# A change to a kernel

A Trainium2 kernel in Tile for eight cores. Each change is traced through the code before it is run; then its result is given, and at the end why.

## The reference

~~~python
import numpy as np
import jax
import jax.numpy as jnp
def _softmax(x, axis=-1):
    return jax.nn.softmax(x, axis=axis)
def _gelu(x):
    return jax.nn.gelu(x, approximate=True)
def _silu(x):
    return jax.nn.silu(x)
def _sigmoid(x):
    return jax.nn.sigmoid(x)
def _layernorm(x, axis=-1, eps=1e-5):
    m = jnp.mean(x, axis=axis, keepdims=True)
    v = jnp.var(x, axis=axis, keepdims=True)
    return (x - m) / jnp.sqrt(v + eps)
def _scatter_add(tgt, idx, src, axis=0):
    return tgt.at[idx].add(src)
def _segment_sum(src, seg, n):
    return jax.ops.segment_sum(src, seg, n)
kernel_name = 'mk_conv_preact_d1_conv_nhwc256_5d8b51'
def setup_float32(seed: int = 0):
    np.random.seed(seed)
    _w = jnp.asarray
    def _rec_inputs():
        import jax
        import jax.numpy as jnp
        _gk = jax.random.key(0)
        x = -0.0003929 + 0.9999 * jax.random.normal(jax.random.fold_in(_gk, 1), (2, 128, 256, 256), jnp.float32)
        return x
    x = _rec_inputs()
    def _L0_conv_setup():
        import jax, jax.numpy as jnp
        import numpy as np
        NUM_HEADS = 4
        key = jax.random.key(0)
        ks = jax.random.split(key, 5)
        B, T, F, C = (2, 128, 256, 256)
        s = 1.0 / np.sqrt(C)
        return {'x': jax.random.normal(ks[0], (B, T, F, C), jnp.float32), 'w_in': jax.random.normal(ks[1], (3 * C, C), jnp.float32) * s, 'b_in': jax.random.normal(ks[2], (3 * C,), jnp.float32) * 0.01, 'w_out': jax.random.normal(ks[3], (C, C), jnp.float32) * s, 'b_out': jax.random.normal(ks[4], (C,), jnp.float32) * 0.01, 'band': 16}
    _L0_conv_all = _L0_conv_setup()
    _L0_conv_in = {k: v for k, v in _L0_conv_all.items() if k in ('w_in', 'b_in', 'w_out', 'b_out', )}
    del _L0_conv_all
    return {
        "x": x,
        "L0_conv_w_in": _L0_conv_in["w_in"],
        "L0_conv_b_in": _L0_conv_in["b_in"],
        "L0_conv_w_out": _L0_conv_in["w_out"],
        "L0_conv_b_out": _L0_conv_in["b_out"],
    }
def reference_float32(x, L0_conv_w_in, L0_conv_b_in, L0_conv_w_out, L0_conv_b_out):
    import jax
    import jax.numpy as jnp
    def _L0_conv_ref(x, w_in, b_in, w_out, b_out, band):
        import jax, jax.numpy as jnp
        import numpy as np
        NUM_HEADS = 4
        B, T, F, C = x.shape
        H = NUM_HEADS
        D = C // H
        x2 = x.reshape(B * T, F, C)
        qkv = x2 @ w_in.T + b_in
        q, k, v = jnp.split(qkv, 3, axis=-1)
        def heads(t):
            return t.reshape(B * T, F, H, D).transpose(0, 2, 1, 3)
        q, k, v = (heads(q), heads(k), heads(v))
        scores = jnp.einsum('bhid,bhjd->bhij', q, k) / jnp.sqrt(jnp.asarray(D, x.dtype))
        i = jnp.arange(F)[:, None]
        j = jnp.arange(F)[None, :]
        keep = jnp.abs(i - j) <= band
        scores = jnp.where(keep, scores, -jnp.inf)
        attn = jax.nn.softmax(scores, axis=-1)
        out = jnp.einsum('bhij,bhjd->bhid', attn, v)
        out = out.transpose(0, 2, 1, 3).reshape(B * T, F, C)
        y = out @ w_out.T + b_out
        return y.reshape(B, T, F, C)
    def _gn(v, G=32, eps=1e-5):
        B_, H_, W_, C_ = v.shape
        g = v.reshape(B_, H_, W_, G, C_ // G)
        m = jnp.mean(g, axis=(1, 2, 4), keepdims=True)
        s = jnp.var(g, axis=(1, 2, 4), keepdims=True)
        return ((g - m) / jnp.sqrt(s + eps)).reshape(v.shape)
    def _ln_c(v, eps=1e-6):
        m = jnp.mean(v, axis=-1, keepdims=True)
        s = jnp.var(v, axis=-1, keepdims=True)
        return (v - m) / jnp.sqrt(s + eps)
    def _ln_t(v, eps=1e-5):
        m = jnp.mean(v, axis=-1, keepdims=True)
        s = jnp.var(v, axis=-1, keepdims=True)
        return (v - m) / jnp.sqrt(s + eps)
    def _to_tokens(v):
        B_, H_, W_, C_ = v.shape
        return v.reshape(B_, H_ * W_, C_)
    def _from_tokens(t, like):
        return t.reshape(like.shape)
    x = x + _L0_conv_ref(_gn(x), L0_conv_w_in, L0_conv_b_in, L0_conv_w_out, L0_conv_b_out, 16)
    return x
_drawn_inputs = setup_float32
def setup_float32(seed=0):
    import zlib
    import numpy as np
    out = dict(_drawn_inputs(seed))
    spreads = {}
    factors = {'L0_conv_b_in': 4.876, 'L0_conv_b_out': 6.043}
    for name, (base, spread) in spreads.items():
        noise = np.random.default_rng([zlib.crc32(name.encode()), seed]).standard_normal(out[name].shape)
        drawn = base * np.exp(spread * noise) if base else spread * noise
        out[name] = jnp.asarray(drawn.astype(out[name].dtype))
    for name, factor in factors.items():
        out[name] = (out[name] * factor).astype(out[name].dtype)
    return out
def setup_inputs():
    return {k: jnp.asarray(v).astype(jnp.bfloat16) for k, v in setup_float32(0).items()}
def reference(**inputs):
    out = reference_float32(**{k: v.astype(jnp.float32) for k, v in inputs.items()})
    return jax.tree.map(lambda v: v.astype(jnp.bfloat16), out)
~~~

## The kernel

This version passes the check below.

~~~python
from contextlib import ExitStack
import ml_dtypes
import numpy as np
from concourse import bass, mybir
from concourse.libnrt import get_dma_mask_from_physical, logical_to_physical_core_id
BF = mybir.dt.bfloat16
F32 = mybir.dt.float32
I32 = mybir.dt.int32
ALU = mybir.AluOpType
ACTF = mybir.ActivationFunctionType
AX = mybir.AxisListType
ENG = mybir.EngineType
GROUPS = [list(range(8))]
NP = 16
D = 6
I0 = [max(0, 64 * jb - 16) for jb in range(4)]
I1 = [min(256, 64 * jb + 80) for jb in range(4)]
OFF = [0, 80, 176, 272]
W = 352
F = 10
PEXP = 71
REXP = 67
LN2 = 0.6931471805599453
VS = 2.0 ** -69
WS = 2.0 ** -69
UPV = 2.0 ** 69
def input_shard_spec():
    return {"x": ("core_a", ("core_b", "hbm"), None, None)}
def _caps():
    i = np.arange(256)
    keep = np.abs(i[:, None] - i[None, :]) <= 16
    cap = np.where(keep, 3e38, -3e38).astype(np.float32)
    return np.concatenate([cap[0:128], cap[128:256]], axis=1)
def _consts():
    ident = np.eye(128, dtype=np.float32)
    mask = np.zeros((128, W), dtype=np.float32)
    for jb in range(4):
        j = 64 * jb + np.arange(64)[:, None]
        i = np.arange(I0[jb], I1[jb])[None, :]
        m = (np.abs(i - j) <= 16).astype(np.float32)
        mask[0:64, OFF[jb]:OFF[jb] + m.shape[1]] = m
        mask[64:128, OFF[jb]:OFF[jb] + m.shape[1]] = m
    cb = np.concatenate([ident, mask], axis=1).astype(ml_dtypes.bfloat16)
    g = np.arange(128) // 8
    blk = (g[:, None] == g[None, :]).astype(np.float32) / (8.0 * 128 * 256)
    sel = np.zeros((8, 128, 8), dtype=np.float32)
    for r in range(8):
        for s in range(8):
            sel[r, :, s] = 1.0 if r // 4 == s // 4 else 0.0
    return cb, blk.astype(np.float32), sel.reshape(8, 128 * 8)
def kernel(tc, ins, outs):
    nc = tc.nc
    x, w_in, b_in = ins["x"], ins["L0_conv_w_in"], ins["L0_conv_b_in"]
    w_out, b_out = ins["L0_conv_w_out"], ins["L0_conv_b_out"]
    out = outs[0]
    xf = x.rearrange("a t f c -> (a t f) c")
    of = out.rearrange("b t f c -> (b t f) c")
    cb_np, cf_np, sel_np = _consts()
    cb_d = nc.inline_tensor(cb_np, name="cb")
    cf_d = nc.inline_tensor(cf_np, name="cf")
    sel_d = nc.inline_tensor(sel_np, name="selt")
    cap_d = nc.inline_tensor(_caps(), name="caps")
    pid = nc.sync.partition_id()
    pid_act = nc.scalar.partition_id()
    with ExitStack() as st:
        per = st.enter_context(tc.sbuf_pool(name="per", bufs=1))
        land = st.enter_context(tc.sbuf_pool(name="land", bufs=D))
        wk = st.enter_context(tc.sbuf_pool(name="wk", bufs=2))
        wk3 = st.enter_context(tc.sbuf_pool(name="wk3", bufs=3))
        ps = st.enter_context(tc.psum_pool(name="ps", bufs=1))
        ring = [0]
        def bank(name="bank"):
            at = ring[0]
            ring[0] = (at + 1) % 6
            return ps.tile([128, 512], F32, name=f"{name}{ring.append(0) or len(ring)}", offset=2048 * at)
        def banks(name="banks"):
            ring[0] += ring[0] % 2
            at = ring[0] % 6
            ring[0] = (at + 2) % 6
            return ps.tile([128, 2, 512], F32, name=f"{name}{ring.append(0) or len(ring)}", offset=2048 * at)
        def single(i, name="one"):
            return ps.tile([128, 512], F32, name=f"{name}{ring.append(0) or len(ring)}", offset=2048 * i)
        def high_banks(name):
            return ps.tile([128, 2, 512], F32, name=f"{name}{ring.append(0) or len(ring)}", offset=2048 * 6)
        cb = per.tile([128, 128 + W], BF, name="cbs")
        nc.scalar.dma_start(out=cb[:], in_=cb_d[:])
        ident, mask = cb[:, 0:128], cb[:, 128:128 + W]
        identp = ident.rearrange("p (r b j) -> p b r j", r=2, b=4)
        xr = [per.tile([128, 4, 256], BF, name=f"x{p}") for p in range(NP)]
        win = per.tile([128, 6, 256], BF, name="win")
        won = per.tile([128, 2, 256], BF, name="won")
        for p in range(NP):
            nc.sync.dma_start(out=xr[p][:], in_=xf[p * 512:(p + 1) * 512, :].rearrange("(p k) c -> p k c", k=4))
        nc.sync.dma_start(out=win[:], in_=w_in.rearrange("(b p) c -> p b c", p=128))
        nc.sync.dma_start(out=won[:], in_=w_out.rearrange("(b p) c -> p b c", p=128))
        blk = per.tile([128, 128], F32, name="blk")
        nc.scalar.dma_start(out=blk[:], in_=cf_d[:])
        sel = per.tile([128, 8], F32, name="sel")
        nc.scalar.dma_start(out=sel[:], in_=sel_d[bass.ds(pid_act, 1), :].rearrange("o (p r) -> (o p) r", p=128))
        bqk = per.tile([128, 6], BF, name="bqk")
        nc.gpsimd.dma_start(out=bqk[:], in_=b_in[:].rearrange("(b p) -> p b", p=128))
        bob = per.tile([128, 256], BF, name="bob")
        nc.scalar.dma_start(out=bob[:], in_=b_out[:].rearrange("(o c) -> o c", o=1).broadcast_to([128, 256]))
        ones = per.tile([128, 64], BF, name="ones")
        warm = per.tile([128, 512], BF, name="warm")
        nc.vector.memset(warm[:], 1.0)
        nc.vector.memset(ones[:], 2.0 ** -PEXP)
        one1 = per.tile([128, 1], BF, name="one1")
        nc.vector.memset(one1[:], 1.0)
        cbias = per.tile([128, 2], F32, name="cbias")
        nc.vector.memset(cbias[:, 0:1], PEXP * LN2)
        nc.vector.memset(cbias[:, 1:2], REXP * LN2)
        nc.scalar.preload_act_table_set("natural_log_exp_and_others")
        mhalf = per.tile([128, 2], F32, name="mhalf")
        nc.vector.memset(mhalf[:], -0.5)
        xT = [per.tile([128, 2, 512], BF, name=f"xT{p}") for p in range(NP)]
        winT = per.tile([128, 2, 768], BF, name="winT")
        woT = per.tile([128, 2, 256], BF, name="woT")
        gram = [single(6), single(7)]
        sums = per.tile([128, 2, 2, F + 1], F32, name="sums")
        nc.vector.memset(sums[:], 0.0)
        def squares_on_pe(p):
            return p >= F or p % 2 == 0
        def transpose_mm(p, h, t, stats=False):
            for k in range(4):
                xs = xr[p][:, k, h * 128:(h + 1) * 128]
                nc.tensor.matmul(t[:, k * 128:(k + 1) * 128], xs, identp, start=True, stop=True)
                if stats and squares_on_pe(p):
                    nc.tensor.matmul(gram[h][:, 0:128], xs, xs, start=(p == 0 and k == 0), stop=False, skip_group_check=True)
            return t
        def transpose_evac(p, h, t, act, stats=False):
            dst = xT[p][:, h, :].rearrange("c (q k) -> c k q", k=4)
            src = t[:].rearrange("c (k q) -> c k q", k=4)
            acc = sums[:, h, 0, p:p + 1] if stats else None
            if act:
                nc.scalar.activation(out=dst, in_=src, func=ACTF.Identity, accum_out=acc)
            elif stats:
                nc.vector.tensor_scalar(out=dst, in0=src, scalar1=1.0, scalar2=0.0, op0=ALU.mult, op1=ALU.add, accum_out=acc)
            else:
                nc.vector.tensor_copy(out=dst, in_=src)
        def squares(p, h, act):
            sq = wk.tile([128, 512], BF, name="sq")
            acc, row = sums[:, h, 1, p:p + 1], xT[p][:, h, :]
            if act:
                nc.scalar.activation(out=sq[:], in_=row, func=ACTF.Square, accum_out=acc)
            else:
                nc.vector.scalar_tensor_tensor(out=sq[:], in0=row, scalar=1.0, in1=row, op0=ALU.mult, op1=ALU.mult,
                                               accum_out=acc)
        def transpose(p, stats, act=(True, True)):
            for h in range(2):
                transpose_evac(p, h, transpose_mm(p, h, bank(), stats), act[h], stats)
            if stats and not squares_on_pe(p):
                for h in range(2):
                    squares(p, h, act[h])
        def win_block(h, q):
            t = bank()
            for b in range(3):
                nc.tensor.matmul(t[:, b * 128:(b + 1) * 128], win[:, q * 3 + b, h * 128:(h + 1) * 128], ident, start=True, stop=True)
            return t
        def win_evac(t, h, q, act):
            dst = winT[:, h, q * 384:(q + 1) * 384]
            if act:
                nc.scalar.activation(out=dst, in_=t[:, 0:384], func=ACTF.Copy)
            else:
                nc.vector.tensor_copy(out=dst, in_=t[:, 0:384])
        def won_block():
            t = single(6)
            for h in range(2):
                for b in range(2):
                    nc.tensor.matmul(t[:, h * 256 + b * 128:h * 256 + (b + 1) * 128], won[:, b, h * 128:(h + 1) * 128], ident,
                                     start=True, stop=True)
            return t
        with tc.manual_schedule(engines={ENG.PE, ENG.DVE, ENG.Activation}):
            idle = single(7)
            for _ in range(7):
                nc.tensor.matmul(idle[:], warm[:, 0:128], warm[:], start=True, stop=True)
            for p in range(F):
                transpose(p, True, (True, False))
            for p in range(F, NP):
                for h in range(2):
                    for k in range(4):
                        xs = xr[p][:, k, h * 128:(h + 1) * 128]
                        last = p == NP - 1 and k == 3
                        nc.tensor.matmul(gram[h][:, 0:128], xs, xs, start=False, stop=last, skip_group_check=True)
                        nc.tensor.matmul(gram[h][:, 128:129], xs, one1[:], start=False, stop=last, skip_group_check=True)
            wt = [win_block(h, q) for h in range(2) for q in range(2)]
            win_evac(wt[0], 0, 0, True)
            win_evac(wt[1], 0, 1, True)
            transpose(F, False)
            transpose(F + 1, False)
            stat = per.tile([128, 2, 2], F32, name="stat")
            for h in range(2):
                nc.vector.tensor_copy(out=sums[:, h, 0, F:F + 1], in_=gram[h][:, 128:129])
                junk = wk.tile([128, 128], F32, name="junk")
                nc.vector.scalar_tensor_tensor(out=junk[:], in0=gram[h][:, 0:128], scalar=1.0, in1=ident, op0=ALU.mult,
                                               op1=ALU.mult, accum_out=sums[:, h, 1, F:F + 1])
            nc.vector.tensor_reduce(out=stat[:], in_=sums[:], axis=AX.X, op=ALU.add)
            win_evac(wt[2], 1, 0, False)
            win_evac(wt[3], 1, 1, False)
            every = per.tile([128, 8, 4], F32, name="every")
            with tc.collective(replica_groups=GROUPS, shared_outs=[every[:]], sems=1) as cc:
                (recv,) = cc.sems
                inc = cc.remote_dma_broadcast_einops(every[:], stat[:].rearrange("p h s -> p (h s)"), remote_sem=recv,
                                                     repeat="R p f -> S p R f")
                cc.wait_inc(recv, inc, acquire=[every[:]])
            ev2 = per.tile([128, 4, 8], F32, name="ev2")
            nc.vector.tensor_tensor(out=ev2[:], in0=every[:].rearrange("p r f -> p f r"),
                                    in1=sel[:].unsqueeze(1).broadcast_to([128, 4, 8]), op=ALU.mult)
            tot = per.tile([128, 4], F32, name="tot")
            nc.vector.tensor_reduce(out=tot[:], in_=ev2[:], axis=AX.X, op=ALU.add)
            gps = single(7)
            nc.tensor.matmul(gps[:, 0:4], blk[:], tot[:], start=True, stop=True)
            for p in range(F + 2, F + 3):
                transpose(p, False)
            tb = [transpose_mm(F + 3, h, bank()) for h in range(2)]
            transpose_evac(F + 3, 0, tb[0], True)
            wob = won_block()
            mv = gps[:, 0:4].rearrange("p (h s) -> p h s", h=2)
            var = per.tile([128, 2], F32, name="var")
            mean = per.tile([128, 2], F32, name="mean")
            nc.vector.tensor_copy(out=mean[:], in_=mv[:, :, 0])
            nc.vector.tensor_tensor(out=var[:], in0=mean[:], in1=mean[:], op=ALU.mult)
            nc.vector.scalar_tensor_tensor(out=var[:], in0=mv[:, :, 1], scalar=1e-5, in1=var[:], op0=ALU.add, op1=ALU.subtract)
            rstd = per.tile([128, 2], F32, name="rstd")
            nc.gpsimd.tensor_tensor(out=rstd[:], in0=var[:], in1=mhalf[:], op=ALU.pow)
            nm = per.tile([128, 2, 2], BF, name="nm")
            nc.vector.tensor_scalar(out=nm[:, :, 0], in0=mean[:], scalar1=-1.0, scalar2=None, op0=ALU.mult)
            nml = per.tile([128, 2], F32, name="nml")
            nc.vector.tensor_tensor(out=nml[:], in0=mean[:], in1=nm[:, :, 0], op=ALU.add)
            nc.vector.tensor_scalar(out=nm[:, :, 1], in0=nml[:], scalar1=-1.0, scalar2=None, op0=ALU.mult)
            ws = per.tile([128, 2, 512], BF, name="ws")
            wv = per.tile([128, 2, 256], BF, name="wv")
            for h in range(2):
                nc.vector.tensor_scalar(out=ws[:, h, 0:512], in0=winT[:, h, 0:512], scalar1=rstd[:, h:h + 1], scalar2=None,
                                        op0=ALU.mult)
            rstdv = per.tile([128, 2], F32, name="rstdv")
            nc.gpsimd.tensor_scalar(out=rstdv[:], in0=rstd[:], scalar1=VS, scalar2=None, op0=ALU.mult)
            for h in range(2):
                nc.scalar.activation(out=wv[:, h, :], in_=winT[:, h, 512:768], func=ACTF.Copy, scale=rstdv[:, h:h + 1])
            qkb = per.tile([128, 4], F32, name="qkb")
            def biases_mm(fbs):
                qps = single(7)
                for u, fb in enumerate(fbs):
                    for h in range(2):
                        wt_ = ws[:, h, fb * 128:(fb + 1) * 128] if fb < 4 else wv[:, h, (fb - 4) * 128:(fb - 3) * 128]
                        nc.tensor.matmul(qps[:, u * 2:u * 2 + 2], wt_, nm[:, h, :],
                                         start=(h == 0), stop=(h == 1))
                return qps
            def biases_add(qps, fbs, at):
                o = qkb[:, at:at + 2]
                nc.vector.tensor_reduce(out=o, in_=qps[:, 0:4].rearrange("p (b s) -> p b s", s=2), axis=AX.X, op=ALU.add)
                nc.vector.scalar_tensor_tensor(out=o, in0=o, scalar=UPV if at else 1.0, in1=bqk[:, fbs[0]:fbs[0] + 2],
                                               op0=ALU.mult, op1=ALU.add)
            biases_add(biases_mm((0, 1)), (0, 1), 0)
        bo = per.tile([128, 256], BF, name="bo")
        bv = per.tile([128, 2, 2], BF, name="bv")
        bvx = per.tile([128, 2, 2, 128], BF, name="bvx")
        def out_bias_a():
            nc.vector.tensor_scalar(out=bv[:, :, 0], in0=qkb[:, 2:4], scalar1=UPV, scalar2=None, op0=ALU.mult)
            nc.vector.scalar_tensor_tensor(out=bv[:, :, 1], in0=qkb[:, 2:4], scalar=UPV, in1=bv[:, :, 0], op0=ALU.mult,
                                           op1=ALU.subtract)
            nc.vector.tensor_copy(out=bvx[:], in_=bv[:].unsqueeze(3).broadcast_to([128, 2, 2, 128]))
        def out_bias_b():
            vps = single(7)
            for h in range(2):
                for s in range(2):
                    nc.tensor.matmul(vps[:, 0:256], bvx[:, h, s, :], woT[:, h, :], start=(h == 0 and s == 0),
                                     stop=(h == 1 and s == 1))
            nc.vector.tensor_tensor(out=bo[:], in0=vps[:, 0:256], in1=bob[:], op=ALU.add)
        qk, v, P, oT, LS, OB, SB, QB, VB = {}, {}, {}, {}, {}, {}, {}, {}, {}
        def qk_pair(p, hp):
            QB[p, hp] = [bank(), bank()]
            for u, fb in enumerate((hp, 2 + hp)):
                for h in range(2):
                    nc.tensor.matmul(QB[p, hp][u][:], ws[:, h, fb * 128:(fb + 1) * 128],
                                     xT[p][:, h, :].rearrange("c (b r j) -> c r b j", b=4, r=2), start=(h == 0), stop=(h == 1))
        def q_evac(p, hp, act):
            dst, t, b = qk[p][:, hp, :], QB[p, hp][0][:], qkb[:, hp:hp + 1]
            if act:
                nc.scalar.activation(out=dst, in_=t, func=ACTF.Identity, bias=b)
            else:
                nc.vector.tensor_scalar(out=dst, in0=t, scalar1=b, scalar2=None, op0=ALU.add)
        def k_evac(p, hp, act):
            dst, t = qk[p][:, 2 + hp, :], QB[p, hp][1][:]
            if act:
                nc.scalar.activation(out=dst, in_=t, func=ACTF.Copy)
            else:
                nc.vector.tensor_copy(out=dst, in_=t)
        def v_block(p):
            tt = VB[p] = VB.get(p) or [bank(), bank()]
            for jb in range(4):
                for h in range(2):
                    lt = xT[p][:, h, jb * 128:(jb + 1) * 128]
                    nc.tensor.matmul(tt[jb // 2][:, (jb % 2) * 256:(jb % 2) * 256 + 256], lt, wv[:, h, :],
                                     start=(h == 0), stop=(h == 1))
        def v_evac(p, act):
            for g in range(2):
                dst = v[p][:, 2 * g:2 * g + 2, :]
                src = VB[p][g][:].rearrange("p (u c) -> p u c", u=2)
                if act:
                    nc.scalar.activation(out=dst, in_=src, func=ACTF.Copy)
                else:
                    nc.vector.tensor_copy(out=dst, in_=src)
        def xadd(p):
            nc.gpsimd.tensor_tensor(out=xr[p][:], in0=xr[p][:], in1=bo[:].unsqueeze(1).broadcast_to([128, 4, 256]), op=ALU.add)
        def stage_s(p, hps=(0, 1)):
            if 0 in hps:
                P[p] = wk.tile([128, 4, W], BF, name="P")
                SB[p] = [banks(), banks()]
            for hp in hps:
                for jb in range(4):
                    for rg in range(2):
                        for r in range(2):
                            nc.tensor.matmul(SB[p][hp][64 * r:64 * r + 64, rg, OFF[jb]:OFF[jb] + I1[jb] - I0[jb]],
                                             qk[p][64 * rg:64 * rg + 64, 2 + hp, r * 256 + jb * 64:r * 256 + jb * 64 + 64],
                                             qk[p][64 * rg:64 * rg + 64, hp, r * 256 + I0[jb]:r * 256 + I1[jb]],
                                             start=True, stop=True, tile_position=(64 * rg, 64 * r))
        def exp_p(p, hps=(0, 1)):
            for hp in hps:
                nc.scalar.activation(out=P[p][:, 2 * hp:2 * hp + 2, :], in_=SB[p][hp][:, :, 0:W], func=ACTF.Exp, scale=0.125,
                                     bias=cbias[:, 0:1])
        def mask_p(p, heads=slice(0, 4)):
            n = heads.stop - heads.start
            nc.vector.tensor_tensor(out=P[p][:, heads, :], in0=P[p][:, heads, :],
                                    in1=mask.unsqueeze(1).broadcast_to([128, n, W]), op=ALU.mult)
        def windows(dst, p, is_l):
            for hp in range(2):
                for jb in range(4):
                    for r in range(2):
                        for c in range(2):
                            h = hp * 2 + c
                            rows = slice(64 * r, 64 * r + 64)
                            lt = ones[rows, :] if is_l else v[p][rows, jb, h * 64:h * 64 + 64]
                            nc.tensor.matmul(dst[r][64 * c:64 * c + 64, hp * 256 + I0[jb]:hp * 256 + I1[jb]], lt,
                                             P[p][rows, h, OFF[jb]:OFF[jb] + I1[jb] - I0[jb]],
                                             start=(hp == 0 and jb == 0), stop=(jb == 3),
                                             tile_position=(64 * r, 64 * c), skip_group_check=True)
        def stage_o(p):
            OB[p] = high_banks("ob")
            windows([OB[p][:, 0, :], OB[p][:, 1, :]], p, False)
        def stage_l(p):
            L = [bank(), bank()]
            windows(L, p, True)
            LS[p] = wk.tile([128, 2, 512], F32, name="ls")
            for r in range(2):
                nc.scalar.activation(out=LS[p][:, r, :], in_=L[r][:], func=ACTF.Ln)
        def recip(p):
            nc.scalar.activation(out=LS[p][:], in_=LS[p][:], func=ACTF.Exp, scale=-1.0, bias=cbias[:, 1:2])
        def norm(p):
            oT[p] = wk.tile([128, 2, 512], BF, name="oT")
            nc.vector.tensor_tensor(out=oT[p][:].rearrange("p a (r i) -> p r a i", r=2),
                                    in0=OB[p][:].rearrange("p r (a i) -> p r a i", a=2),
                                    in1=LS[p][:].rearrange("p r (a i) -> p r a i", a=2), op=ALU.mult)
        def stage_y(p):
            for g in range(2):
                t = bank()
                for u in range(2):
                    k = g * 2 + u
                    for hp in range(2):
                        lt = oT[p][:, hp, :].rearrange("f (q k) -> f k q", k=4)[:, k, :]
                        nc.tensor.matmul(t[:, u * 256:(u + 1) * 256], lt, woT[:, hp, :], start=(hp == 0), stop=(hp == 1))
                xs = xr[p][:, g * 2:g * 2 + 2, :]
                nc.vector.tensor_tensor(out=xs, in0=t[:].rearrange("p (u c) -> p u c", u=2), in1=xs, op=ALU.add)
        BLOCKS = [[p, p + 1] for p in range(0, NP, 2)]
        PARTS = [[1, 2, 3], [4, 5, 6, 7]]
        cur = {"n": 0}
        fin = per.tile([128, NP, 4], F32, name="fin")
        def open_block():
            cur["pairs"] = BLOCKS[cur["n"]]
            cur["slots"] = [land.tile([128, 7, 4, 256], BF, name="slot") for _ in cur["pairs"]]
            cur["parts"] = [PARTS for p in cur["pairs"]]
            cur["cm"] = tc.collective(replica_groups=GROUPS, shared_outs=[t[:] for t in cur["slots"]],
                                      sems=sum(len(part) for part in cur["parts"]), alternate_barrier_sems=True,
                                      stream=cur["n"] % 2)
            cur["cc"] = cur["cm"].__enter__()
            cur["n"] += 1
        def stage_send(p):
            u = cur["pairs"].index(p)
            cc, slot, parts = cur["cc"], cur["slots"][u], cur["parts"][u]
            at = sum(len(part) for part in cur["parts"][:u])
            for arm in tc.SwitchCoreId(engines=[ENG.Pool], n=128):
                r = arm.logical % 8
                if r == 0:
                    if u == 0:
                        cc.wait_entry_barrier(synchronizes=[])
                    for i, part in enumerate(parts):
                        total = 0
                        for s in part:
                            src = logical_to_physical_core_id(arm.logical + s, arm.node_id_4)
                            total += get_dma_mask_from_physical(src, int(arm) % 128).bit_count()
                        cc.wait_inc(cc.sems[at + i], total, acquire=[slot[:, part[0] - 1:part[-1]]])
                else:
                    i = [r in part for part in parts].index(True)
                    dst = logical_to_physical_core_id(arm.logical - r, arm.node_id_4)
                    cc.remote_dma(slot[:, r - 1], xr[p][:], remote_sem=cc.sems[at + i], pid=dst % 8,
                                  routing_id=arm.pa.rid, dma_engine_mask=get_dma_mask_from_physical(int(arm) % 128, dst))
            nc.gpsimd.tensor_scalar(out=fin[:, p, :], in0=xr[p][:, :, 0], scalar1=0.0, scalar2=None, op0=ALU.mult)
            if p == cur["pairs"][-1]:
                cur["cm"].__exit__(None, None, None)
            with tc.If(pid == 0):
                nc.sync.dma_start(out=of[p * 512:(p + 1) * 512, :].rearrange("(p k) c -> p k c", k=4), in_=xr[p][:])
                for r in range(1, 8):
                    o = r * 8192 + p * 512
                    nc.sync.dma_start(out=of[o:o + 512, :].rearrange("(p k) c -> p k c", k=4), in_=slot[:, r - 1])
            if p == cur["pairs"][-1] and p + 1 < NP:
                open_block()
        open_block()
        with tc.manual_schedule(engines={ENG.PE, ENG.Activation, ENG.DVE, ENG.Pool}):
            def new_qk(p):
                qk[p] = wk.tile([128, 4, 512], BF, name="qk")
                v[p] = wk.tile([128, 4, 256], BF, name="v")
            new_qk(0)
            qk_pair(0, 0)
            nc.scalar.activation(out=woT[:], in_=wob[:].rearrange("p (h c) -> p h c", h=2), func=ACTF.Copy, scale=WS)
            q_evac(0, 0, False)
            k_evac(0, 0, True)
            transpose_evac(F + 3, 1, tb[1], True)
            qk_pair(0, 1)
            qb = biases_mm((4, 5))
            q_evac(0, 1, False)
            k_evac(0, 1, True)
            biases_add(qb, (4, 5), 2)
            VB[0] = [bank(), bank()]
            stage_s(0, (0,))
            exp_p(0, (0,))
            tb = transpose_mm(F + 4, 0, single(6))
            transpose_evac(F + 4, 0, tb, True)
            v_block(0)
            v_evac(0, False)
            stage_s(0, (1,))
            exp_p(0, (1,))
            out_bias_a()
            tb = transpose_mm(F + 4, 1, single(6))
            transpose_evac(F + 4, 1, tb, True)
            for n in range(NP + 1):
                m, d = n + 1, n - 1
                if n >= 1:
                    stage_l(d)
                    recip(d)
                    if n >= 2:
                        stage_y(d - 1)
                        stage_send(d - 1)
                    stage_o(d)
                if 1 <= n < NP:
                    stage_s(n)
                    exp_p(n)
                    v_block(n)
                    v_evac(n, True)
                if n >= 1:
                    norm(d)
                if n == 0:
                    mask_p(0, slice(0, 2))
                    mask_p(0, slice(2, 4))
                elif n < NP:
                    mask_p(n)
                if n == NP:
                    stage_y(d)
                    stage_send(d)
                if m < NP:
                    new_qk(m)
                    qk_pair(m, 0)
                    if n == 0:
                        out_bias_b()
                        tb = transpose_mm(F + 5, 0, single(6))
                    q_evac(m, 0, False)
                    k_evac(m, 0, True)
                    if n == 0:
                        transpose_evac(F + 5, 0, tb, True)
                    qk_pair(m, 1)
                    q_evac(m, 1, True)
                    k_evac(m, 1, False)
                    if n == 0:
                        xadd(0)
                    xadd(m)
                if n == 8:
                    transpose_evac(F + 5, 1, transpose_mm(F + 5, 1, bank()), False)
        red = per.tile([128, 2], F32, name="red")
        bad = per.tile([128, 1], BF, name="bad")
        nc.vector.tensor_reduce(out=red[:, 0:1], in_=fin[:].rearrange("p n k -> p (n k)"), axis=AX.X, op=ALU.add)
        nc.vector.tensor_copy(out=bad[:], in_=red[:, 0:1])
        fps = single(0)
        nc.tensor.matmul(fps[:, 0:1], warm[:, 0:128], bad[:], start=True, stop=True)
        good = per.tile([128, 4], F32, name="good")
        nc.vector.tensor_scalar(out=good[:], in0=fps[:, 0:1].broadcast_to([128, 4]), scalar1=0.0, scalar2=None, op0=ALU.is_equal)
        goods = per.tile([128, 8, 4], F32, name="goods")
        with tc.collective(replica_groups=GROUPS, shared_outs=[goods[:]], sems=1) as cc:
            (recv,) = cc.sems
            inc = cc.remote_dma_broadcast_einops(goods[:], good[:], remote_sem=recv, repeat="R p f -> S p R f")
            cc.wait_inc(recv, inc, acquire=[goods[:]])
        allgood = per.tile([128, 1], I32, name="allgood")
        nc.vector.tensor_reduce(out=red[:, 1:2], in_=goods[:].rearrange("p r f -> p (r f)"), axis=AX.X, op=ALU.min)
        nc.vector.tensor_copy(out=allgood[:], in_=red[:, 1:2])
        flag = nc.values_load(allgood[0:1, 0:1], min_val=0, max_val=1)
        with tc.If(flag < 1):
            cap = per.tile([128, 2, 256], F32, name="cap")
            nc.sync.dma_start(out=cap[:].rearrange("p b j -> p (b j)"), in_=cap_d[:])
            xs, xst, qf, vf, oh = xr[0], xT[0], xT[1], xT[2], xT[3]
            ks, got = xT[4], per.tile([128, 8, 256], BF, name="got")
            sm = per.tile([128, 256], F32, name="sm")
            mx = per.tile([128, 4], F32, name="mx")
            pf = per.tile([128, 256], BF, name="pf")
            pt = per.tile([128, 256], BF, name="pt")
            with tc.For_i(0, NP * 512, 512) as row:
                nc.sync.dma_start(out=xs[:], in_=xf[bass.ds(row, 512), :].rearrange("(p k) c -> p k c", k=4))
                for h in range(2):
                    t = single(h)
                    for k in range(4):
                        nc.tensor.matmul(t[:, k * 128:(k + 1) * 128], xs[:, k, h * 128:(h + 1) * 128], ident, start=True, stop=True)
                    nc.vector.tensor_copy(out=xst[:, h, :].rearrange("c (q k) -> c k q", k=4),
                                          in_=t[:].rearrange("c (k q) -> c k q", k=4))
                for fb in range(4):
                    t = single(2 + fb)
                    for h in range(2):
                        nc.tensor.matmul(t[:], ws[:, h, fb * 128:(fb + 1) * 128], xst[:, h, :], start=(h == 0), stop=(h == 1))
                    if fb < 2:
                        nc.vector.tensor_scalar(out=qf[:, fb, :], in0=t[:], scalar1=qkb[:, fb:fb + 1], scalar2=None, op0=ALU.add)
                    else:
                        nc.vector.tensor_copy(out=ks[:, fb - 2, :], in_=t[:])
                vv = vf[:].rearrange("p a (b c) -> p (a b) c", b=2)
                for tb in range(4):
                    t = single(6 + tb % 2)
                    for h in range(2):
                        nc.tensor.matmul(t[:, 0:256], xst[:, h, tb * 128:(tb + 1) * 128], wv[:, h, :], start=(h == 0), stop=(h == 1))
                    nc.scalar.activation(out=vv[:, tb, :], in_=t[:, 0:256], func=ACTF.Copy, scale=UPV)
                for r in range(2):
                    for head in range(4):
                        hp, rows = head // 2, slice(64 * (head % 2), 64 * (head % 2) + 64)
                        for qb in range(2):
                            at = r * 256 + qb * 128
                            t, u, w = single(0), single(1), single(2)
                            nc.tensor.matmul(t[:, 0:256], qf[rows, hp, at:at + 128], ks[rows, hp, r * 256:r * 256 + 256],
                                             start=True, stop=True)
                            nc.vector.tensor_tensor(out=sm[:], in0=t[:, 0:256], in1=cap[:, qb, :], op=ALU.min)
                            nc.vector.tensor_reduce(out=mx[:, 0:1], in_=sm[:], axis=AX.X, op=ALU.max)
                            nc.vector.tensor_scalar(out=mx[:, 1:2], in0=mx[:, 0:1], scalar1=-0.125, scalar2=None, op0=ALU.mult)
                            nc.scalar.activation(out=pf[:], in_=sm[:], func=ACTF.Exp, scale=0.125, bias=mx[:, 1:2],
                                                 accum_out=mx[:, 2:3])
                            nc.vector.reciprocal(mx[:, 3:4], mx[:, 2:3])
                            nc.vector.tensor_scalar(out=pf[:], in0=pf[:], scalar1=mx[:, 3:4], scalar2=None, op0=ALU.mult)
                            for kb in range(2):
                                nc.tensor.matmul(u[:, kb * 128:(kb + 1) * 128], pf[:, kb * 128:(kb + 1) * 128], ident,
                                                 start=True, stop=True)
                            nc.vector.tensor_copy(out=pt[:], in_=u[:, 0:256])
                            for kb in range(2):
                                nc.tensor.matmul(w[rows, 0:128], vv[:, 2 * r + kb, head * 64:head * 64 + 64],
                                                 pt[:, kb * 128:(kb + 1) * 128], start=(kb == 0), stop=(kb == 1),
                                                 tile_position=(0, 64 * (head % 2)))
                            nc.vector.tensor_copy(out=oh[rows, hp, at:at + 128], in_=w[rows, 0:128])
                nc.vector.tensor_tensor(out=xs[:], in0=xs[:], in1=bo[:].unsqueeze(1).broadcast_to([128, 4, 256]), op=ALU.add)
                for k in range(4):
                    t = single(3 + k % 2)
                    for hp in range(2):
                        nc.tensor.matmul(t[:, 0:256], oh[:, hp, :].rearrange("f (q k) -> f k q", k=4)[:, k, :], woT[:, hp, :],
                                         start=(hp == 0), stop=(hp == 1))
                    nc.vector.scalar_tensor_tensor(out=xs[:, k, :], in0=t[:, 0:256], scalar=UPV, in1=xs[:, k, :], op0=ALU.mult,
                                                   op1=ALU.add)
                for k in range(4):
                    with tc.collective(replica_groups=GROUPS, shared_outs=[got[:]], sems=1) as cc:
                        (recv,) = cc.sems
                        inc = cc.remote_dma_broadcast_einops(got[:], xs[:, k, :], remote_sem=recv, repeat="R p f -> S p R f")
                        cc.wait_inc(recv, inc, acquire=[got[:]])
                    for r in range(8):
                        nc.sync.dma_start(out=of[bass.ds(row + r * 8192, 512), :].rearrange("(p k) c -> p k c", k=4)[:, k, :], in_=got[:, r])
~~~

## The check

Each version is built for the chip and then run in the instruction-level simulator with its race detector on. The run must end, and the outputs must be finite and agree with the reference within bounds. A version can fail by a data race, a semaphore race, a deadlock, NaN or inf, wrong values, a read of memory that it has not written, or a refusal by the build. The simulator fills memory that was never written with NaN and refuses most reads of bytes that still belong to an earlier tile. Tile gives a tile its slot at its first write; tiles of one tag take their slots in the order in which the code first writes them, while other ready work may be reordered; a deadlock over slots is found when the kernel is built.

## Change 1, to the kernel above

~~~diff
--- before.py
+++ after.py
@@ -18,12 +18,10 @@
 OFF = [0, 80, 176, 272]
 W = 352
 F = 10
-PEXP = 71
-REXP = 67
+REXP = 28
 LN2 = 0.6931471805599453
-VS = 2.0 ** -69
-WS = 2.0 ** -69
-UPV = 2.0 ** 69
+VS, UPV = 2.0 ** -10, 2.0 ** 10
+WS, UPW = 2.0 ** -18, 2.0 ** 18
 def input_shard_spec():
     return {"x": ("core_a", ("core_b", "hbm"), None, None)}
 def _caps():
@@ -104,12 +102,11 @@
         ones = per.tile([128, 64], BF, name="ones")
         warm = per.tile([128, 512], BF, name="warm")
         nc.vector.memset(warm[:], 1.0)
-        nc.vector.memset(ones[:], 2.0 ** -PEXP)
+        nc.vector.memset(ones[:], 1.0)
         one1 = per.tile([128, 1], BF, name="one1")
         nc.vector.memset(one1[:], 1.0)
-        cbias = per.tile([128, 2], F32, name="cbias")
-        nc.vector.memset(cbias[:, 0:1], PEXP * LN2)
-        nc.vector.memset(cbias[:, 1:2], REXP * LN2)
+        cbias = per.tile([128, 1], F32, name="cbias")
+        nc.vector.memset(cbias[:], REXP * LN2)
         nc.scalar.preload_act_table_set("natural_log_exp_and_others")
         mhalf = per.tile([128, 2], F32, name="mhalf")
         nc.vector.memset(mhalf[:], -0.5)
@@ -256,8 +253,8 @@
         bv = per.tile([128, 2, 2], BF, name="bv")
         bvx = per.tile([128, 2, 2, 128], BF, name="bvx")
         def out_bias_a():
-            nc.vector.tensor_scalar(out=bv[:, :, 0], in0=qkb[:, 2:4], scalar1=UPV, scalar2=None, op0=ALU.mult)
-            nc.vector.scalar_tensor_tensor(out=bv[:, :, 1], in0=qkb[:, 2:4], scalar=UPV, in1=bv[:, :, 0], op0=ALU.mult,
+            nc.vector.tensor_scalar(out=bv[:, :, 0], in0=qkb[:, 2:4], scalar1=UPW, scalar2=None, op0=ALU.mult)
+            nc.vector.scalar_tensor_tensor(out=bv[:, :, 1], in0=qkb[:, 2:4], scalar=UPW, in1=bv[:, :, 0], op0=ALU.mult,
                                            op1=ALU.subtract)
             nc.vector.tensor_copy(out=bvx[:], in_=bv[:].unsqueeze(3).broadcast_to([128, 2, 2, 128]))
         def out_bias_b():
@@ -317,8 +314,7 @@
                                              start=True, stop=True, tile_position=(64 * rg, 64 * r))
         def exp_p(p, hps=(0, 1)):
             for hp in hps:
-                nc.scalar.activation(out=P[p][:, 2 * hp:2 * hp + 2, :], in_=SB[p][hp][:, :, 0:W], func=ACTF.Exp, scale=0.125,
-                                     bias=cbias[:, 0:1])
+                nc.scalar.activation(out=P[p][:, 2 * hp:2 * hp + 2, :], in_=SB[p][hp][:, :, 0:W], func=ACTF.Exp, scale=0.125)
         def mask_p(p, heads=slice(0, 4)):
             n = heads.stop - heads.start
             nc.vector.tensor_tensor(out=P[p][:, heads, :], in0=P[p][:, heads, :],
@@ -345,7 +341,7 @@
             for r in range(2):
                 nc.scalar.activation(out=LS[p][:, r, :], in_=L[r][:], func=ACTF.Ln)
         def recip(p):
-            nc.scalar.activation(out=LS[p][:], in_=LS[p][:], func=ACTF.Exp, scale=-1.0, bias=cbias[:, 1:2])
+            nc.scalar.activation(out=LS[p][:], in_=LS[p][:], func=ACTF.Exp, scale=-1.0, bias=cbias[:])
         def norm(p):
             oT[p] = wk.tile([128, 2, 512], BF, name="oT")
             nc.vector.tensor_tensor(out=oT[p][:].rearrange("p a (r i) -> p r a i", r=2),
@@ -552,7 +548,7 @@
                     for hp in range(2):
                         nc.tensor.matmul(t[:, 0:256], oh[:, hp, :].rearrange("f (q k) -> f k q", k=4)[:, k, :], woT[:, hp, :],
                                          start=(hp == 0), stop=(hp == 1))
-                    nc.vector.scalar_tensor_tensor(out=xs[:, k, :], in0=t[:, 0:256], scalar=UPV, in1=xs[:, k, :], op0=ALU.mult,
+                    nc.vector.scalar_tensor_tensor(out=xs[:, k, :], in0=t[:, 0:256], scalar=UPW, in1=xs[:, k, :], op0=ALU.mult,
                                                    op1=ALU.add)
                 for k in range(4):
                     with tc.collective(replica_groups=GROUPS, shared_outs=[got[:]], sems=1) as cc:
~~~

### Trace

1. Hunks in order.
   - Constants: `PEXP` goes; `REXP` 67 → 28; `VS, UPV` become 2^-10, 2^10; `WS` becomes 2^-18; new `UPW` is 2^18.
   - `ones` memset to 1.0 instead of 2^-71; `cbias` shrinks from [128, 2] to [128, 1], with one memset instead of two (pool `per`, SBUF).
   - `out_bias_a`: the two scalars change from `UPV` to `UPW`; tiles `qkb`, `bv`.
   - `exp_p`: the `bias=cbias[:, 0:1]` operand goes; tiles `P`, PSUM `SB`.
   - `recip`: bias `cbias[:, 1:2]` → `cbias[:]`; tile `LS`.
   - Fallback: the final scalar becomes `UPW`; tiles `xs`, PSUM `t`.
   No semaphore, bank, ring position, pool tag or loop bound is touched.

2. Does any removed name survive? `PEXP` stood in the `ones` memset and in the first `cbias` memset; both lines are replaced. `cbias[:, 0:1]` stood in `exp_p` and `cbias[:, 1:2]` in `recip`; both are replaced. `UPW` is defined at module level, before the closures and the fallback use it. No dangling name remains.

3. Who writes `cbias` before the first read? `nc.vector.memset(cbias[:], REXP * LN2)` fills all of [128, 1]. The first reader is `recip(0)` at n = 1, on ScalarE. Tile tracks this read after write and places the wait. The operand is a [128, 1] fp32 per-partition SBUF value, which the Trainium skill's ScalarE page allows as a bias. The value is 28 · 0.693147 = 19.408.

4. Is Exp without a bias operand legal? The affine is `func(scale * in + bias)`, and the ScalarE page allows scale and bias as immediates. The same file calls `func=ACTF.Ln` with no bias and scale 0.125 was already an immediate. The call reads PSUM [128, 2, 352] and writes bf16 SBUF; neither shape has changed. Columns 0:352 are all written by `stage_s`: widths 80, 96, 96, 80 at offsets 0, 80, 176, 272 end at 352. No unwritten byte is read.

5. The main path's scale, by hand.
   - Before: P = 2^71·e, v carries 2^-69, so OB = 2^2·Σe·v. L = 2^71·2^-71·Σe = Σe. `recip` gives 2^67/Σe, so oT = 2^69·attn. woT carries 2^-69, so y has scale 1.
   - After: P = e, v carries 2^-10, so OB = 2^-10·Σe·v. L = 1·Σe. `recip` gives 2^28/Σe, so oT = 2^18·attn. woT carries 2^-18, so y again has scale 1.
   The exponents close: -10 + 28 - 18 = 0.

6. Do both heads of the scaling come from the named constants? v: `rstdv` is `rstd` times `VS`, then `wv` is `winT[:, h, 512:768]` with `scale=rstdv[:, h:h + 1]`, so v carries 2^-10. w_out: `nc.scalar.activation(out=woT[:], ... scale=WS)` carries 2^-18. Both follow the edited constants without an edit of their own.

7. The v bias. `biases_mm((4, 5))` multiplies `wv` by `nm`, giving 2^-10 times the mean correction. `biases_add(qb, (4, 5), 2)` has `at` = 2, so its scalar is `UPV` = 2^10, and `qkb[:, 2:4]` is the true bias. This line must keep `UPV`, and it does.
   Then `out_bias_a` needs to undo `WS`: bv high part = 2^18·b rounded to bf16, low part = 2^18·b minus that high part. Both statements use `UPW`, so the pair is consistent. `out_bias_b` sums `bvx` against `woT`: 2^18 · 2^-18 = 1, then adds `bob`. Had one of the two kept `UPV`, the residual would be enormous; neither does.

8. The fallback. `vv` is evacuated with `scale=UPV`, so 2^-10 · 2^10 = 1 and v is true. `pf` is normalized with no outside scale, so `oh` is true attention output. `oh` times `woT` carries 2^-18, and the last line multiplies by `UPW` = 2^18. `bo` there is the true output bias of step 7. The branch closes as well, and its q and k use `ws`, which never carried `VS`.

9. Range: can the lower exponent lose values for the given inputs? x is normalized, rows of w_in have standard deviation 1/16 over 256 channels, so q and k elements are near unit size. A score is a sum of 64 products times 0.125, of standard deviation about 1, with extremes of a handful. Exp then lies roughly between 1e-3 and 1e3, far from the bf16 and fp32 ends. L is a sum of 17 to 33 such terms, about 15 to a few hundred; it is the same quantity as before, so Ln sees the same inputs.
   The exponent for `recip` is 19.4 minus about 3 to 6, so about 13 to 17: finite, around 2^22. OB is about 2^-10 times tens, LS about 2^22, and oT about 2^16 to 2^18. woT is about 2^-18/16 = 2^-22. All are normal bf16 numbers, and powers of two cost no mantissa there.

10. Outside the band, exp is computed on unmasked scores and then multiplied by 0 in `mask_p`. An inf there would give NaN, but step 9 keeps scores near single digits while overflow needs a score above about 88. Before, with 2^71, overflow came at about 39.5, so the upper limit has widened.
    The lower one is reduced: P becomes subnormal near -87. The drawn scores do not approach it.

11. Does `flag` still come out 1? `fin` is 0 times xr column 0, a finite number, so the sum is 0, the matmul gives 0, `is_equal` gives 1 on each core, and the min of `goods` is 1. `tc.If(flag < 1)` is skipped. The guard itself is unedited.

12. Precision. The exp argument is now s/8 in place of s/8 + 49.2, and the recip argument shrinks from about 42 to 15. fp32 rounding of the argument is finer, so the error does not grow. `ones` at 1.0 is exact in bf16, as 2^-71 was.

13. Ordering and groups. `windows` still opens each bank with `start=(hp == 0 and jb == 0)`, and no matmul was added, so the accumulation bits behave as before. The removed memset carried a dependence only for the removed bias read; no explicit wait goes with it. ScalarE has one fewer cross-engine read in `exp_p`, and `recip` still depends on the remaining memset. No new pair of unordered accesses appears. SBUF use does not grow.

14. Weighing. Every scale product returns to 1 in the main path, the output bias and the fallback. The riskiest new access is the `UPV`/`UPW` split, where one missed site would give wrong values; it closes with `scalar=UPW` in both `out_bias_a` lines and `UPV if at else 1.0` in `biases_add`. The forecast is that the version passes.

Verdict before the run: it passes the check (chance of passing: 95 in 100).

### Result

The version passed the check.

## Why change 1 passed

A near version produced NaN or inf:

~~~text
concourse.bass_interp.WorkerFailure: Worker process crashed during simulation: 1 (exit code 1), 2 (exit code 1), 3 (exit code 1), 4 (exit code 1), 5 (exit code 1), 6 (exit code 1), 7 (exit code 1), 8 (exit code 1)
Worker 1 raised bass_rust.NonfiniteError: dt.float32@banks47_642_set:[[1024, 128], [512, 2], [1, 352]]_acted has 5327 nonfinite elements, 5.911532315340909%
(The other workers' errors are in this exception's `raised`, and on stderr.)
~~~

From that version to this one (the hunks that bear on the fault; 3 others are left out):

~~~diff
--- before.py
+++ after.py
@@ -19,10 +19,8 @@
 W = 352
 F = 10
-PEXP = 125
-REXP = 67
+REXP = 28
 LN2 = 0.6931471805599453
-VS = 2.0 ** -69
-WS = 2.0 ** -69
-UPV = 2.0 ** 69
+VS, UPV = 2.0 ** -10, 2.0 ** 10
+WS, UPW = 2.0 ** -18, 2.0 ** 18
 def input_shard_spec():
     return {"x": ("core_a", ("core_b", "hbm"), None, None)}
@@ -105,10 +103,9 @@
         warm = per.tile([128, 512], BF, name="warm")
         nc.vector.memset(warm[:], 1.0)
-        nc.vector.memset(ones[:], 2.0 ** -PEXP)
+        nc.vector.memset(ones[:], 1.0)
         one1 = per.tile([128, 1], BF, name="one1")
         nc.vector.memset(one1[:], 1.0)
-        cbias = per.tile([128, 2], F32, name="cbias")
-        nc.vector.memset(cbias[:, 0:1], PEXP * LN2)
-        nc.vector.memset(cbias[:, 1:2], REXP * LN2)
+        cbias = per.tile([128, 1], F32, name="cbias")
+        nc.vector.memset(cbias[:], REXP * LN2)
         nc.scalar.preload_act_table_set("natural_log_exp_and_others")
         mhalf = per.tile([128, 2], F32, name="mhalf")
@@ -318,6 +315,5 @@
         def exp_p(p, hps=(0, 1)):
             for hp in hps:
-                nc.scalar.activation(out=P[p][:, 2 * hp:2 * hp + 2, :], in_=SB[p][hp][:, :, 0:W], func=ACTF.Exp, scale=0.125,
-                                     bias=cbias[:, 0:1])
+                nc.scalar.activation(out=P[p][:, 2 * hp:2 * hp + 2, :], in_=SB[p][hp][:, :, 0:W], func=ACTF.Exp, scale=0.125)
         def mask_p(p, heads=slice(0, 4)):
             n = heads.stop - heads.start
~~~

Exp takes raw scores with no row maximum subtracted, so its offset fixes how large a score may be before fp32 overflows. The deciding line is `func=ACTF.Exp, scale=0.125` with no bias: inf needs s/8 above 128·ln2 = 88.7. The near version had `PEXP = 125` and `bias=cbias[:, 0:1]`, adding 86.6. That left 3·ln2, about 2.08, which ordinary scores pass. Its message names a float32 `banks` tile with strides 1024 and 512 and width 352, which matches `SB[p][hp][:, :, 0:W]`; only `stage_s` calls `banks()`, and only `exp_p` reads those tiles, so the instruction is the Exp of `exp_p`. The count agrees: 5327 of 128·2·352 = 90112 is 5.91 %. The passing parent also had a bias, but 71 left 57·ln2 = 39.5.

The rescaling then has to cancel. It does: `VS` 2^-10, `REXP` 28 and `WS` 2^-18 multiply to 1. `biases_add` keeps `UPV` for `wv`, while `out_bias_a` and the fallback use `UPW` for `woT`. The rule comes from the code's arithmetic and the message. Had the near version run on a chip, `fin` would be expected to steer it into the fallback; not run.

The trace in hindsight. Step 10 decided it: it names the overflow limits 39.5 and 88, and step 5 closes the exponents. Step 14 is false in "one missed site would give wrong values". If only the first `out_bias_a` line kept `UPV`, the second would store 2^18·b minus the rounded 2^10·b, and the two parts would still sum to about 2^18·b. A stale fallback scalar would also stay hidden while `flag` is 1. Step 14 also ranks the `UPV`/`UPW` split above the exp offset, which is where the near version broke. Step 9's score spread "about 1" was an estimate: 5.9 % above 2.08 suggests about 1.3 if the scores are Gaussian, still far from 88. The result settles the doubts about range and scale on the main path; the fallback's scaling rests on reading alone.

To carry over. When power-of-two scales around an unshifted softmax move, compute the largest score each exp offset allows before fp32 overflow, then multiply the scales through every path that uses the scaled weights, biases and fallback included.
